# A change to a kernel

A Trainium2 kernel in Tile for eight cores. Each change is traced through the code before it is run; then its result is given, and at the end why.

## The inputs

From the reference program:

~~~python
kernel_name = 'mk_prb_d1_jaxref_r4_6976b7'
~~~

The reference program's inputs, by name, type and shape, before any split over the cores:

~~~text
L0_attn_x: bfloat16 [4, 2048, 256]
L0_attn_Wq: bfloat16 [256, 1024]
L0_attn_Wk: bfloat16 [256, 1024]
L0_attn_Wv: bfloat16 [256, 512]
L0_attn_conv_q: bfloat16 [1024, 4]
L0_attn_conv_k: bfloat16 [1024, 4]
L0_attn_conv_v: bfloat16 [512, 4]
L0_attn_Wb: bfloat16 [256, 8]
L0_attn_Wa: bfloat16 [256, 8]
L0_attn_A_log: bfloat16 [8]
L0_attn_dt_bias: bfloat16 [8]
L0_attn_Wg: bfloat16 [256, 512]
L0_attn_norm_w: bfloat16 [64]
L0_attn_Wo: bfloat16 [512, 256]
L0_ffn_Wg: bfloat16 [256, 8]
L0_ffn_W1: bfloat16 [8, 256, 512]
L0_ffn_b1: bfloat16 [8, 512]
L0_ffn_W2: bfloat16 [8, 512, 256]
L0_ffn_b2: bfloat16 [8, 256]
~~~

## The kernel

This version passes the check below.

~~~python
import concourse.bass as bass
import concourse.tile as tile
from concourse import mybir
from concourse.kernels.custom_comms.mesh import tile_mesh_allgather_device
F32 = mybir.dt.float32
BF16 = mybir.dt.bfloat16
F16 = mybir.dt.float16
I32 = mybir.dt.int32
AF = mybir.ActivationFunctionType
OP = mybir.AluOpType
AX = mybir.AxisListType
P = 128
NT = 16
NG = 4
H = 4
DV = 64
E = 4
LEVELS = (2, 4, 8, 16, 32, 64)
def input_shard_spec():
    b = ("core_a", "core_b")
    return {
        "L0_attn_x": (b, None, None),
        "L0_attn_Wq": (None, "hbm"),
        "L0_attn_Wk": (None, "hbm"),
        "L0_attn_Wv": (None, "hbm"),
        "L0_attn_conv_q": ("hbm", None),
        "L0_attn_conv_k": ("hbm", None),
        "L0_attn_conv_v": ("hbm", None),
        "L0_attn_Wb": (None, "hbm"),
        "L0_attn_Wa": (None, "hbm"),
        "L0_attn_A_log": ("hbm",),
        "L0_attn_dt_bias": ("hbm",),
        "L0_attn_Wg": (None, "hbm"),
        "L0_attn_Wo": ("hbm", None),
        "L0_ffn_W1": ("hbm", None, None),
        "L0_ffn_b1": ("hbm", None),
        "L0_ffn_W2": ("hbm", None, None),
        "L0_ffn_b2": ("hbm", None),
    }
def bc(ap, axis, n):
    a = ap.unsqueeze(axis)
    shape = list(a.shape)
    shape[axis] = n
    return a.to_broadcast(shape)
def kernel(tc, ins, outs):
    nc = tc.nc
    ins = {k: v[tuple(slice(None) for _ in v.shape)] for k, v in ins.items()}
    out = outs[0]
    V, S, G, PE = nc.vector, nc.scalar, nc.gpsimd, nc.tensor
    x_d = ins["L0_attn_x"]
    pid = V.partition_id()
    hoff = V.snap((pid % 2) * E)
    from contextlib import ExitStack
    with ExitStack() as st:
        cst = st.enter_context(tc.sbuf_pool(name="cst", bufs=1))
        wk = st.enter_context(tc.sbuf_pool(name="wk", bufs=2))
        ps = st.enter_context(tc.psum_pool(name="ps", bufs=1))
        late = st.enter_context(tc.sbuf_pool(name="late", bufs=1))
        wsrc_cm = tc.sbuf_pool(name="wsrc", bufs=1)
        wsrc = wsrc_cm.__enter__()
        setup_cm = tc.sbuf_pool(name="setup", bufs=1)
        su = setup_cm.__enter__()
        def psum(tag, shape, dt=F32, bufs=2):
            return ps.tile(shape, dt, name=tag, tag=tag, bufs=bufs)
        x_sb = cst.tile([P, NT, 256], BF16, name="x_sb")
        xr = x_d[0].rearrange("(n p) d -> p n d", p=P)
        for g in range(NG):
            (nc.sync if g % 2 == 0 else nc.scalar).dma_start(
                out=x_sb[:, 4 * g:4 * g + 4, :], in_=xr[:, 4 * g:4 * g + 4, :])
        def load_conv(nm):
            nc.scalar.dma_start(out=wraw[nm][:], in_=ins["L0_attn_W" + nm].rearrange("(k p) c -> p k c", p=P))
            nc.scalar.dma_start(out=cwb[nm][:], in_=ins["L0_attn_conv_" + nm].partition_broadcast(P))
        wsm = cst.tile([P, 2, 16], BF16, name="wsm")
        for i, (nm, c0, c1) in enumerate((("L0_ffn_Wg", 0, 8), ("L0_attn_Wb", 8, 12), ("L0_attn_Wa", 12, 16))):
            nc.sync.dma_start(out=wsm[:, :, c0:c1], in_=ins[nm].rearrange("(k p) c -> p k c", p=P))
        dtb = cst.tile([P, H], BF16, name="dtb")
        nc.sync.dma_start(out=dtb[:], in_=ins["L0_attn_dt_bias"].partition_broadcast(P))
        alog = cst.tile([P, H], BF16, name="alog")
        nc.sync.dma_start(out=alog[:], in_=ins["L0_attn_A_log"].partition_broadcast(P))
        wraw, cwb = {}, {}
        for nm, n, tg in (("k", 512, "b"), ("v", 256, "s"), ("q", 512, "b")):
            wraw[nm] = wsrc.tile([P, 2, n], BF16, name="wraw" + nm, tag="wraw" + tg)
            cwb[nm] = wsrc.tile([P, n, 4], BF16, name="cwb" + nm, tag="cwb" + tg)
        load_conv("k")
        load_conv("v")
        wg = cst.tile([P, 2, 256], BF16, name="wg")
        nc.sync.dma_start(out=wg[:], in_=ins["L0_attn_Wg"].rearrange("(k p) c -> p k c", p=P))
        wo_raw = su.tile([P, 2, 256], BF16, name="wo_raw")
        nc.sync.dma_start(out=wo_raw[:], in_=ins["L0_attn_Wo"].rearrange("(k p) c -> p k c", p=P))
        nw = cst.tile([P, 1], BF16, name="nw")
        for r in range(2):
            nc.sync.dma_start(out=nw[64 * r:64 * r + 64, :], in_=ins["L0_attn_norm_w"].unsqueeze(1))
        w1 = cst.tile([P, E, 2, 512], BF16, name="w1")
        w2 = cst.tile([P, E, 4, 256], BF16, name="w2")
        for e in range(E):
            nc.sync.dma_start(out=w1[:, e], in_=ins["L0_ffn_W1"][e].rearrange("(k p) c -> p k c", p=P))
            nc.sync.dma_start(out=w2[:, e], in_=ins["L0_ffn_W2"][e].rearrange("(k p) c -> p k c", p=P))
        b1r = su.tile([16, P], BF16, name="b1r")
        nc.sync.dma_start(out=b1r[:], in_=ins["L0_ffn_b1"].rearrange("e (m p) -> (e m) p", p=P))
        b2 = cst.tile([E, 256], BF16, name="b2")
        nc.sync.dma_start(out=b2[:], in_=ins["L0_ffn_b2"])
        i32f = cst.tile([P, P], F32, name="i32f")
        G.memset(i32f[:], 0.0)
        G.affine_select(out=i32f[:], in_=i32f[:], compare_op=OP.not_equal, fill=1.0, base=0,
                        pattern=[[-1, P]], channel_multiplier=1)
        ib = cst.tile([P, P], BF16, name="ib")
        G.tensor_copy(ib[:], i32f[:])
        ih = cst.tile([P, P], F16, name="ih")
        G.tensor_copy(ih[:], i32f[:])
        u128 = cst.tile([P, P], F32, name="u128")
        G.memset(u128[:], 1.0)
        G.affine_select(out=u128[:], in_=u128[:], compare_op=OP.is_ge, fill=0.0, base=0,
                        pattern=[[1, P]], channel_multiplier=-1)
        ones32 = cst.tile([P, P], F32, name="ones32")
        G.memset(ones32[:], 1.0)
        onesb = cst.tile([P, P], BF16, name="onesb")
        G.memset(onesb[:], 1.0)
        rev8 = cst.tile([P, 8], F32, name="rev8")
        for e in range(8):
            G.memset(rev8[:, e:e + 1], 8.0 - e)
        negm = cst.tile([P, P], BF16, name="negm")
        G.memset(negm[:], 0.0)
        G.affine_select(out=negm[:], in_=negm[:], compare_op=OP.is_ge, fill=-1e30, base=0,
                        pattern=[[1, P]], channel_multiplier=-1)
        wf = {}
        def fold(nm, n):
            wf[nm] = cst.tile([P, 2, 4, n], BF16, name="wf" + nm)
            for k in range(2):
                for j in range(4):
                    G.tensor_tensor(wf[nm][:, k, j, :], wraw[nm][:, k, :], cwb[nm][:, :, j], OP.mult)
        fold("k", 512)
        load_conv("q")
        fold("v", 256)
        fold("q", 512)
        def rsqrt(pool, xin, shape, tagp, iters=3):
            it = pool.tile(shape, I32, name=tagp + "i", tag=tagp + "i")
            y = pool.tile(shape, F32, name=tagp + "y", tag=tagp + "y")
            t = pool.tile(shape, F32, name=tagp + "t", tag=tagp + "t")
            V.tensor_scalar(it[:], xin.bitcast(I32), 1, None, OP.logical_shift_right)
            V.tensor_scalar(y[:].bitcast(I32), it[:], -1.0, float(0x5F3759DF), OP.mult, OP.add)
            for _ in range(iters):
                V.tensor_tensor(t[:], y[:], y[:], OP.mult)
                V.scalar_tensor_tensor(t[:], xin, -0.5, t[:], OP.mult, OP.mult)
                V.scalar_tensor_tensor(y[:], t[:], 1.5, y[:], OP.add, OP.mult)
            return y
        mv = cst.tile([P, NT, 2], F32, name="mv")
        xnT = cst.tile([P, 2, 3 + NT * P], BF16, name="xnT")
        G.memset(xnT[:, :, 0:3], 0.0)
        sm_ps = psum("pA", [P, NT, 16])
        for t in range(NT):
            bs = wk.tile([P, 6], F32, name="bs", bufs=4)
            V.bn_stats(bs[:], x_sb[:, t, :])
            V.bn_aggr(mv[:, t, :], bs[:])
        ve = su.tile([P, NT], F32, name="ve")
        V.tensor_scalar(ve[:], mv[:, :, 1], 1e-5, None, OP.add)
        rstd = rsqrt(cst, ve[:], [P, NT], "ln")
        nmr = su.tile([P, NT], F32, name="nmr")
        V.scalar_tensor_tensor(nmr[:], mv[:, :, 0], -1.0, rstd[:], OP.mult, OP.mult)
        for g in range(NG):
            xT = su.tile([P, 2, 512], BF16, name="xT", bufs=2)
            for k in range(2):
                pt = psum("pB", [P, 512], BF16)
                for i in range(4):
                    t = 4 * g + i
                    PE.transpose(pt[:, i * P:(i + 1) * P], x_sb[:, t, k * P:(k + 1) * P], ib[:])
                S.activation(xT[:, k, :], pt[:], AF.Copy)
            for i in range(4):
                t = 4 * g + i
                for k in range(2):
                    PE.matmul(sm_ps[:, t, :], xT[:, k, i * P:(i + 1) * P], wsm[:, k, :], start=(k == 0), stop=(k == 1))
        for g in range(NG):
            xns = []
            for i in range(4):
                t = 4 * g + i
                xn = su.tile([P, 256], BF16, name="xn", bufs=6)
                if i % 2 == 0:
                    V.tensor_scalar(xn[:], x_sb[:, t, :], mv[:, t, 0:1], rstd[:, t:t + 1], OP.subtract, OP.mult)
                else:
                    S.activation(xn[:], x_sb[:, t, :], AF.Identity, bias=nmr[:, t:t + 1], scale=rstd[:, t:t + 1])
                xns.append(xn)
            for k in range(2):
                pt = psum("pC", [P, 512], BF16, bufs=3)
                for i in range(4):
                    PE.transpose(pt[:, i * P:(i + 1) * P], xns[i][:, k * P:(k + 1) * P], ib[:])
                dst = xnT[:, k, 3 + g * 512:3 + (g + 1) * 512]
                if k == 0:
                    V.tensor_copy(dst, pt[:])
                else:
                    S.activation(dst, pt[:], AF.Copy)
        cs_ps = psum("pB", [P, 16])
        for k in range(2):
            PE.matmul(cs_ps[:], onesb[:], wsm[:, k, :], start=(k == 0), stop=(k == 1))
        csum = cst.tile([P, 16], F32, name="csum")
        V.tensor_copy(csum[:], cs_ps[:])
        z = cst.tile([P, NT, 16], F32, name="z")
        tmp = su.tile([P, NT, 16], F32, name="ztmp")
        V.tensor_tensor(tmp[:], bc(mv[:, :, 0], 2, 16), bc(csum[:], 1, NT), OP.mult)
        V.tensor_tensor(z[:], sm_ps[:], tmp[:], OP.subtract)
        V.tensor_tensor(z[:], z[:], bc(rstd[:], 2, 16), OP.mult)
        def sm(name, shape=None, pool=None):
            return (pool or su).tile(shape or [P, NT, H], F32, name=name)
        ab = sm("ab")
        V.scalar_tensor_tensor(ab[:], z[:, :, 8:12], -1.0, z[:, :, 8:12], OP.mult, OP.min)
        eb = sm("eb")
        S.activation(eb[:], ab[:], AF.Exp)
        nb = sm("nb")
        V.scalar_tensor_tensor(nb[:], z[:, :, 8:12], 0.0, eb[:], OP.is_ge, OP.max)
        V.tensor_scalar(eb[:], eb[:], 1.0, None, OP.add)
        V.reciprocal(eb[:], eb[:])
        beta = cst.tile([P, NT, H], F32, name="beta")
        V.tensor_tensor(beta[:], nb[:], eb[:], OP.mult)
        u = sm("u")
        V.tensor_tensor(u[:], z[:, :, 12:16], bc(dtb[:], 1, NT), OP.add)
        au = sm("au")
        V.scalar_tensor_tensor(au[:], u[:], -1.0, u[:], OP.mult, OP.min)
        yy = sm("yy")
        S.activation(yy[:], au[:], AF.Exp)
        ww = sm("ww")
        V.tensor_scalar(ww[:], yy[:], 1.0, None, OP.add)
        ln = sm("ln")
        S.activation(ln[:], ww[:], AF.Ln)
        wm = sm("wm")
        V.tensor_scalar(wm[:], ww[:], -1.0, None, OP.add)
        isz = sm("isz")
        V.tensor_scalar(isz[:], wm[:], 0.0, None, OP.is_equal)
        V.tensor_tensor(wm[:], wm[:], isz[:], OP.add)
        V.tensor_tensor(ln[:], ln[:], isz[:], OP.add)
        V.reciprocal(wm[:], wm[:])
        V.tensor_tensor(ln[:], ln[:], wm[:], OP.mult)
        V.tensor_tensor(ln[:], ln[:], yy[:], OP.mult)
        V.scalar_tensor_tensor(ln[:], u[:], 0.0, ln[:], OP.max, OP.add)
        ea = sm("ea", [P, H])
        S.activation(ea[:], alog[:], AF.Exp)
        gg = cst.tile([P, NT, H], F32, name="gg")
        V.scalar_tensor_tensor(gg[:], ln[:], -1.0, bc(ea[:], 1, NT), OP.mult, OP.mult)
        ggf = gg[:].rearrange("p n h -> p (n h)")
        gc_ps = psum("pB", [P, 64])
        PE.matmul(gc_ps[:], u128[:], ggf, start=True, stop=True)
        gcum = cst.tile([P, 64], F32, name="gcum")
        V.tensor_copy(gcum[:], gc_ps[:])
        ngc = cst.tile([P, 64], F32, name="ngc")
        V.tensor_scalar(ngc[:], gcum[:], -1.0, None, OP.mult)
        gt_ps = psum("pB", [P, 64])
        PE.matmul(gt_ps[:], ones32[:], ggf, start=True, stop=True)
        eG = cst.tile([P, NT, H], F32, name="eG")
        S.activation(eG[:].rearrange("p n h -> p (n h)"), gcum[:], AF.Exp)
        dec = cst.tile([P, NT, H], F32, name="dec")
        S.activation(dec[:].rearrange("p n h -> p (n h)"), gt_ps[:], AF.Exp)
        ed_t = sm("ed_t", [P, 64])
        V.tensor_tensor(ed_t[:], gt_ps[:], gcum[:], OP.subtract)
        V.tensor_scalar(ed_t[:], ed_t[:], 0.0, None, OP.min)
        eD = cst.tile([P, NT, H], F32, name="eD")
        S.activation(eD[:].rearrange("p n h -> p (n h)"), ed_t[:], AF.Exp)
        D = cst.tile([P, NT, H, P], F16, name="D")
        for n in range(NT):
            dp = psum("pC", [P, H, P], bufs=3)
            for h in range(H):
                PE.matmul(dp[:, h, :], gg[:, n, h:h + 1].to_broadcast([P, P]), u128[:], start=True, stop=False)
                PE.matmul(dp[:, h, :], ib[:], negm[:], start=False, stop=True)
            for h in range(H):
                S.activation(D[:, n, h, :], dp[:, h, :], AF.Exp, bias=ngc[:, 4 * n + h:4 * n + h + 1])
        l = z[:, :, 0:8]
        def first_onehot(lv, tagp):
            m = sm(tagp + "m", [P, NT])
            V.tensor_reduce(m[:], lv, AX.X, OP.max)
            eq = sm(tagp + "eq", [P, NT, 8])
            V.tensor_tensor(eq[:], lv, bc(m[:], 2, 8), OP.is_equal)
            V.tensor_tensor(eq[:], eq[:], bc(rev8[:], 1, NT), OP.mult)
            mx = sm(tagp + "mx", [P, NT])
            V.tensor_reduce(mx[:], eq[:], AX.X, OP.max)
            V.tensor_tensor(eq[:], eq[:], bc(mx[:], 2, 8), OP.is_equal)
            return m, eq
        ma, oh1 = first_onehot(l, "r1")
        l2 = sm("l2", [P, NT, 8])
        V.scalar_tensor_tensor(l2[:], oh1[:], -1e30, l, OP.mult, OP.add)
        mb, oh2 = first_onehot(l2[:], "r2")
        dl = sm("dl", [P, NT])
        V.tensor_tensor(dl[:], mb[:], ma[:], OP.subtract)
        e2 = sm("e2", [P, NT])
        S.activation(e2[:], dl[:], AF.Exp)
        s1 = sm("s1", [P, NT])
        V.tensor_scalar(s1[:], e2[:], 1.0, None, OP.add)
        V.reciprocal(s1[:], s1[:])
        V.tensor_tensor(e2[:], e2[:], s1[:], OP.mult)
        sc8 = sm("sc8", [P, NT, 8])
        V.tensor_tensor(sc8[:], oh1[:], bc(s1[:], 2, 8), OP.mult)
        V.tensor_tensor(oh2[:], oh2[:], bc(e2[:], 2, 8), OP.mult)
        V.tensor_tensor(sc8[:], sc8[:], oh2[:], OP.add)
        sc = cst.tile([P, NT, E], F32, name="sc")
        V.tensor_copy(sc[:], sc8[:, :, bass.ds(hoff, E)])
        scb = sm("scb")
        scT = cst.tile([E, NT * P], BF16, name="scT")
        scbb = su.tile([P, NT, E], BF16, name="scbb")
        V.tensor_copy(scbb[:], sc[:])
        for g in range(NG):
            pt = psum("pB", [E, 512], BF16)
            for i in range(4):
                PE.transpose(pt[:, i * P:(i + 1) * P], scbb[:, 4 * g + i, :], ib[:])
            V.tensor_copy(scT[:, g * 512:(g + 1) * 512], pt[:])
        lm = cst.tile([P, len(LEVELS), 64], F32, name="lm")
        G.memset(lm[:], 1.0)
        for li, s in enumerate(LEVELS):
            v = lm[:, li, :].rearrange("p (m c) -> p m c", c=s)
            G.affine_select(out=v, in_=v, compare_op=OP.is_ge, fill=0.0, base=0,
                            pattern=[[-2 * s, 64 // s], [0, s]], channel_multiplier=1)
            G.affine_select(out=v, in_=v, compare_op=OP.is_ge, fill=0.0, base=s - 1,
                            pattern=[[2 * s, 64 // s], [0, s]], channel_multiplier=-1)
        m1f = su.tile([P, 64, 2], F32, name="m1f")
        G.memset(m1f[:], 0.0)
        G.affine_select(out=m1f[:, :, 0:1], in_=m1f[:, :, 0:1], compare_op=OP.not_equal, fill=1.0, base=-1,
                        pattern=[[-2, 64], [0, 1]], channel_multiplier=1)
        m1 = cst.tile([P, P], F16, name="m1")
        G.tensor_copy(m1[:], m1f[:].rearrange("p a b -> p (a b)"))
        b1c = cst.tile([P, 16], F32, name="b1c")
        pt = psum("pA", [P, 16], BF16)
        PE.transpose(pt[:], b1r[:], ib[:16, :16])
        V.tensor_copy(b1c[:], pt[:])
        wo = cst.tile([P, 2, 256], BF16, name="wo")
        nwf = cst.tile([P, 1], F32, name="nwf")
        V.tensor_copy(nwf[:], nw[:])
        V.tensor_scalar(wo[:], wo_raw[:], nwf[:], None, OP.mult)
        setup_cm.__exit__(None, None, None)
        wsrc_cm.__exit__(None, None, None)
        late2 = st.enter_context(tc.sbuf_pool(name="late2", bufs=1))
        NP = NT // 2
        d_phase = [True]
        pairs = {}
        faccs = {}
        S0 = wk.tile([P, H, DV], F32, name="Sd")
        G.memset(S0[:], 0.0)
        Sb0 = wk.tile([P, H, DV], BF16, name="Sb")
        G.memset(Sb0[:], 0.0)
        state = {"Sd": S0, "Sb": Sb0}
        def proj_steps(p):
            d = pairs.setdefault(p, {})
            t0 = p * 256
            steps = []
            def alloc():
                d["kq"] = late.tile([P, H, 2, 256], BF16, name="kq", bufs=3)
                d["vg"] = late.tile([P, 2, 2, 256], BF16, name="vg", bufs=4)
                d["sq"] = late.tile([P, H, 2, 256], BF16, name="sq", bufs=1)
            def qk(h):
                def f():
                    if h == 0:
                        alloc()
                    pp = psum("pA", [P, 2, 256])
                    for w, nm in ((0, "k"), (1, "q")):
                        n = 0
                        for k in range(2):
                            for j in range(4):
                                PE.matmul(pp[:, w, :], wf[nm][:, k, j, h * P:(h + 1) * P],
                                          xnT[:, k, t0 + j:t0 + j + 256], start=(n == 0), stop=(n == 7))
                                n += 1
                    S.activation(d["kq"][:, h], pp[:], AF.Silu)
                    G.tensor_tensor(d["sq"][:, h], d["kq"][:, h], d["kq"][:, h], OP.mult)
                return f
            def vgs(i):
                def f():
                    a0 = t0 + i * P
                    pp = psum("pA", [P, 2, 256])
                    n = 0
                    for k in range(2):
                        for j in range(4):
                            PE.matmul(pp[:, 0, :], xnT[:, k, a0 + j:a0 + j + P], wf["v"][:, k, j, :],
                                      start=(n == 0), stop=(n == 7))
                            n += 1
                    for k in range(2):
                        PE.matmul(pp[:, 1, :], xnT[:, k, a0 + 3:a0 + 3 + P], wg[:, k, :], start=(k == 0), stop=(k == 1))
                    S.activation(d["vg"][:, i], pp[:], AF.Silu)
                return f
            def norms():
                sl = slice(2 * p, 2 * p + 2)
                ss_ps = psum("pB", [P, 2, H, 2])
                for h in range(H):
                    for i in range(2):
                        for w in range(2):
                            PE.matmul(ss_ps[:, i, h, w:w + 1], d["sq"][:, h, w, i * P:(i + 1) * P], onesb[:, 0:1],
                                      start=True, stop=True)
                ss = wk.tile([P, 2, H, 2], F32, name="ss")
                V.tensor_scalar(ss[:], ss_ps[:], 1e-6, None, OP.add)
                rn = rsqrt(wk, ss[:], [P, 2, H, 2], "rn", 2)
                rk = rn[:, :, :, 0]
                d["rkc"] = wk.tile([P, 2, H], F32, name="rkc", bufs=3)
                V.tensor_copy(d["rkc"][:], rk)
                d["nbk"] = wk.tile([P, 2, H], F32, name="nbk", bufs=3)
                V.scalar_tensor_tensor(d["nbk"][:], rk, -1.0, beta[:, sl, :], OP.mult, OP.mult)
                d["nbe"] = wk.tile([P, 2, H], F32, name="nbe", bufs=4)
                V.tensor_tensor(d["nbe"][:], d["nbk"][:], eG[:, sl, :], OP.mult)
                d["rkd"] = wk.tile([P, 2, H], F32, name="rkd", bufs=4)
                V.tensor_tensor(d["rkd"][:], rk, eD[:, sl, :], OP.mult)
                d["sq_"] = wk.tile([P, 2, H], F32, name="sq_", bufs=4)
                V.tensor_scalar(d["sq_"][:], rn[:, :, :, 1], float(128 ** -0.5), None, OP.mult)
                d["cv"] = late.tile([P, 2, H, DV], BF16, name="cv", bufs=3)
                V.tensor_tensor(d["cv"][:], d["vg"][:, :, 0, :].rearrange("p n (h d) -> p n h d", h=H),
                                bc(beta[:, sl, :], 3, DV), OP.mult)
            for h in range(H):
                steps.append(qk(h))
            for i in range(2):
                steps.append(vgs(i))
            steps.append(norms)
            return steps
        def gram_steps(p):
            d = pairs[p]
            def start():
                kp = psum("pB", [P, 2, H, P], BF16)
                for i in range(2):
                    for h in range(H):
                        PE.transpose(kp[:, i, h, :], d["kq"][:, h, 0, i * P:(i + 1) * P], ib[:])
                d["kt"] = late.tile([P, 2, H, P], BF16, name="kt", bufs=3)
                S.activation(d["kt"][:], kp[:], AF.Copy)
                d["mp"] = late.tile([P, 2, H, 2, P], F16, name="mp", bufs=3)
                d["N"] = late.tile([P, 2, H, P], F16, name="N", bufs=2)
                d["T"] = late.tile([P, 2, H, P], F16, name="T", bufs=2)
                d["Vt"] = late.tile([P, 2, H, P], F16, name="Vt", bufs=3)
            def gram(i, hh):
                def f():
                    cs = slice(i * P, (i + 1) * P)
                    gp = psum("pC", [P, 2, 2, P], bufs=3)
                    for h2 in range(2):
                        h = 2 * hh + h2
                        PE.matmul(gp[:, h2], d["kq"][:, h, 0, cs], d["kq"][:, h, :, cs], start=True, stop=True)
                    for h2 in range(2):
                        h = 2 * hh + h2
                        V.scalar_tensor_tensor(d["mp"][:, i, h], gp[:, h2], d["rkc"][:, i, h:h + 1],
                                               bc(D[:, 2 * p + i, h, :], 1, 2), OP.mult, OP.mult)
                return f
            def nstep(i):
                def f():
                    ap_ = psum("pC", [P, H, P], bufs=3)
                    for h in range(H):
                        PE.matmul(ap_[:, h, :], d["mp"][:, i, h, 0, :], ih[:], start=True, stop=True)
                    V.tensor_tensor(d["N"][:, i], ap_[:], bc(d["nbk"][:, i, :], 2, P), OP.mult)
                    T = d["T"]
                    G.tensor_tensor(T[:, i], d["N"][:, i], bc(m1[:], 1, H), OP.mult)
                    G.tensor_tensor(T[:, i], T[:, i], bc(ih[:], 1, H), OP.add)
                return f
            def vstep(i):
                def f():
                    vp = psum("pC", [P, H, P], bufs=3)
                    for h in range(H):
                        PE.matmul(vp[:, h, :], d["T"][:, i, h, :], ih[:], start=True, stop=True)
                    S.activation(d["Vt"][:, i], vp[:], AF.Copy)
                return f
            return [start] + [gram(i, hh) for i in range(2) for hh in range(2)] + \
                [nstep(0), nstep(1), vstep(0), vstep(1)]
        def inv_steps(p):
            d = pairs[p]
            steps = []
            def lv(ap, s):
                return ap.rearrange("p (m r c) -> p m r c", r=2, c=s)
            def ystep(li, s):
                def f():
                    yp = psum("pC", [P, 8, 64], bufs=3)
                    for x in range(8):
                        i, h = divmod(x, H)
                        PE.matmul(yp[:, x, :].rearrange("p (m c) -> p m c", c=s), d["N"][:, i, h, :],
                                  lv(d["Vt"][:, i, h, :], s)[:, :, 1, :], start=True, stop=True)
                    d["Y"] = wk.tile([P, 8, 64], F16, name="Y")
                    V.tensor_tensor(d["Y"][:], yp[:], bc(lm[:, li, :], 1, 8), OP.mult)
                return f
            def wstep(li, s):
                def f():
                    wp = psum("pC", [P, 8, 64], bufs=3)
                    for x in range(8):
                        i, h = divmod(x, H)
                        PE.matmul(wp[:, x, :].rearrange("p (m c) -> p m c", c=s), ih[:],
                                  lv(d["Vt"][:, i, h, :], s)[:, :, 1, :], start=True, stop=False)
                        PE.matmul(wp[:, x, :], d["T"][:, i, h, :], d["Y"][:, x, :], start=False, stop=True)
                    odd = d["Vt"][:].rearrange("p i h (m r c) -> p (i h m) r c", r=2, c=s)[:, :, 1, :]
                    S.activation(odd, wp[:].rearrange("p x (m c) -> p (x m) c", c=s), AF.Copy)
                return f
            def tstep(li, s):
                def f():
                    tp = psum("pC", [P, 8, 64], bufs=3)
                    for x in range(8):
                        i, h = divmod(x, H)
                        PE.matmul(tp[:, x, :].rearrange("p (m c) -> p m c", c=s), d["Vt"][:, i, h, :],
                                  lv(ih[:], s)[:, :, 0, :], start=True, stop=True)
                    ev = d["T"][:].rearrange("p i h (m r c) -> p (i h m) r c", r=2, c=s)[:, :, 0, :]
                    tv = tp[:].rearrange("p x (m c) -> p (x m) c", c=s)
                    if li % 2 == 0:
                        V.tensor_copy(ev, tv)
                    else:
                        S.activation(ev, tv, AF.Copy)
                return f
            for li, s in enumerate(LEVELS):
                steps.append(ystep(li, s))
                steps.append(wstep(li, s))
                if s < 64:
                    steps.append(tstep(li, s))
            return steps
        def chain_steps(p):
            d = pairs[p]
            steps = []
            def one(i):
                n = 2 * p + i
                cs = slice(i * P, (i + 1) * P)
                c = {}
                def s1():
                    if i == 0:
                        d["o4"] = late2.tile([P, 2, H, DV], F32, name="o4", bufs=2)
                    kqp = psum("pD", [P, 2, H, DV], bufs=1)
                    for w in range(2):
                        for h in range(H):
                            PE.matmul(kqp[:, w, h, :], d["kq"][:, h, w, cs], state["Sb"][:, h, :], start=True, stop=True)
                    rt = wk.tile([P, H, DV], F32, name="rt")
                    V.tensor_tensor(rt[:], kqp[:, 0], bc(d["nbe"][:, i, :], 2, DV), OP.mult)
                    c["R"] = wk.tile([P, H, DV], BF16, name="R")
                    V.tensor_tensor(c["R"][:], rt[:], d["cv"][:, i], OP.add)
                    c["oq"] = wk.tile([P, H, DV], F32, name="oq")
                    V.tensor_tensor(c["oq"][:], kqp[:, 1], bc(eG[:, n, :], 2, DV), OP.mult)
                def s2():
                    up = psum("pD", [P, H, DV], bufs=1)
                    for h in range(H):
                        PE.matmul(up[:, h, :], d["Vt"][:, i, h, :], c["R"][:, h, :], start=True, stop=True)
                    if n < NT - 1:
                        c["U2"] = wk.tile([P, H, DV], BF16, name="U2")
                        V.tensor_tensor(c["U2"][:], up[:], bc(d["rkd"][:, i, :], 2, DV), OP.mult)
                    c["U"] = wk.tile([P, H, DV], BF16, name="U")
                    S.activation(c["U"][:], up[:], AF.Copy)
                def s3():
                    so = psum("pD", [P, 2, H, DV], bufs=1)
                    if n < NT - 1:
                        for h in range(H):
                            PE.matmul(so[:, 0, h, :], d["kt"][:, i, h, :], c["U2"][:, h, :], start=True, stop=True)
                        Sb = wk.tile([P, H, DV], BF16, name="Sb")
                        V.tensor_tensor(Sb[:], so[:, 0], state["Sd"][:], OP.add)
                        if n < NT - 2:
                            S32 = wk.tile([P, H, DV], F32, name="S32")
                            V.tensor_tensor(S32[:], so[:, 0], state["Sd"][:], OP.add)
                            Sd = wk.tile([P, H, DV], F32, name="Sd")
                            G.tensor_tensor(Sd[:], S32[:], bc(dec[:, n + 1, :], 2, DV), OP.mult)
                            state["Sd"] = Sd
                        state["Sb"] = Sb
                    for h in range(H):
                        PE.matmul(so[:, 1, h, :], d["mp"][:, i, h, 1, :], c["U"][:, h, :], start=True, stop=True)
                    V.tensor_tensor(d["o4"][:, i], c["oq"][:], so[:, 1], OP.add)
                return [s1, s2, s3]
            return one(0) + one(1)
        def out_steps(p):
            d = pairs[p]
            def o1():
                o4 = d["o4"][:].rearrange("p n h d -> p (n h) d")
                o2 = late2.tile([P, 8, DV], F32, name="o2", bufs=1)
                G.tensor_tensor(o2[:], o4, o4, OP.mult)
                gt = late2.tile([P, 8, DV], F32, name="gt", bufs=2)
                G.tensor_tensor(gt[:].rearrange("p (n h) d -> p n (h d)", n=2),
                                d["o4"][:].rearrange("p n h d -> p n (h d)"), d["vg"][:, :, 1, :], OP.mult)
                os_ = wk.tile([P, 8], F32, name="os_")
                V.tensor_reduce(os_[:], o2[:], AX.X, OP.add)
                sqf = d["sq_"][:].rearrange("p n h -> p (n h)")
                va = wk.tile([P, 8], F32, name="va")
                V.tensor_tensor(va[:], sqf, sqf, OP.mult)
                V.tensor_tensor(va[:], va[:], os_[:], OP.mult)
                V.tensor_scalar(va[:], va[:], 1.0 / 64, 1e-5, OP.mult, OP.add)
                yv = rsqrt(wk, va[:], [P, 8], "on", 2)
                fv = wk.tile([P, 8], F32, name="fv")
                V.tensor_tensor(fv[:], yv[:], sqf, OP.mult)
                d["og"] = late2.tile([P, 2, 256], BF16, name="og", bufs=2)
                V.tensor_tensor(d["og"][:].rearrange("p n (h d) -> p (n h) d", h=H), gt[:], bc(fv[:], 2, DV), OP.mult)
            def o2_():
                pt = psum("pB", [P, 2, 2, P], BF16)
                for i in range(2):
                    for k in range(2):
                        PE.transpose(pt[:, i, k, :], d["og"][:, i, k * P:(k + 1) * P], ib[:])
                ot = late2.tile([P, 2, 2, P], BF16, name="ot", bufs=2)
                S.activation(ot[:], pt[:], AF.Copy)
                part = d["part"] = late2.tile([P, 2, 256], BF16, name="part", bufs=2)
                pp = psum("pB", [P, 2, 256])
                for i in range(2):
                    n = 2 * p + i
                    PE.matmul(pp[:, i, :], scT[:, n * P:(n + 1) * P], b2[:], start=True, stop=False)
                    for k in range(2):
                        PE.matmul(pp[:, i, :], ot[:, i, k, :], wo[:, k, :], start=False, stop=(k == 1))
                o = 2 * (p % 2)
                V.tensor_tensor(part[:], pp[:], faccs[p // 2][:, o:o + 2, :], OP.add)
            def exch():
                every = late2.tile([P, 8, 512], BF16, name="every")
                tile_mesh_allgather_device(tc, every[:], d["part"][:].rearrange("p n d -> p (n d)"), "R p f -> S p R f",
                                           replica_groups=[list(range(8))])
                for b in range(4):
                    res = late2.tile([P, 2, 256], BF16, name="res", bufs=2)
                    V.tensor_tensor(res[:].rearrange("p n d -> p (n d)"), every[:, 2 * b, :], every[:, 2 * b + 1, :], OP.add)
                    nc.sync.dma_start(out=out[b].rearrange("(n p) d -> p n d", p=P)[:, 2 * p:2 * p + 2, :], in_=res[:])
            return [o1, o2_, exch]
        def ffn_steps(g):
            steps = []
            def first(e, c):
                def f():
                    if e == 0:
                        faccs[g] = late.tile([P, 4, 256], F32, name="facc", bufs=3)
                    c["hT"] = late.tile([P, 4, 512], BF16, name="hT", bufs=2)
                    for m in range(4):
                        hstep(e, c, m)
                return f
            def hstep(e, c, m):
                pp = psum("pA", [P, 512])
                for k in range(2):
                    PE.matmul(pp[:], w1[:, e, k, m * P:(m + 1) * P],
                              xnT[:, k, 3 + g * 512:3 + (g + 1) * 512], start=(k == 0), stop=(k == 1))
                if m % 4 != 3 and not d_phase[0]:
                    S.activation(c["hT"][:, m, :], pp[:], AF.Relu, bias=b1c[:, e * 4 + m:e * 4 + m + 1])
                else:
                    V.tensor_scalar(c["hT"][:, m, :], pp[:], b1c[:, e * 4 + m:e * 4 + m + 1], 0.0, OP.add, OP.max)
            def ystep(e, c, ii):
                def f():
                    yp = psum("pB", [P, 2, 256])
                    for i2 in range(2):
                        i = 2 * ii + i2
                        n = 4 * g + i
                        for m in range(4):
                            PE.matmul(yp[:, i2, :], c["hT"][:, m, i * P:(i + 1) * P], w2[:, e, m, :],
                                      start=(m == 0), stop=(m == 3))
                    for i2 in range(2):
                        n = 4 * g + 2 * ii + i2
                        fa = faccs[g][:, 2 * ii + i2, :]
                        if e == 0:
                            xh = wk.tile([P, 256], BF16, name="xh")
                            G.tensor_scalar(xh[:], x_sb[:, n, :], 0.5, 0.0, OP.mult, OP.add)
                            V.scalar_tensor_tensor(fa, yp[:, i2], sc[:, n, e:e + 1], xh[:], OP.mult, OP.add)
                        else:
                            V.scalar_tensor_tensor(fa, yp[:, i2], sc[:, n, e:e + 1], fa, OP.mult, OP.add)
                return f
            for e in range(E):
                c = {}
                steps.append(first(e, c))
                steps.append(ystep(e, c, 0))
                steps.append(ystep(e, c, 1))
            return steps
        def merge(*lists):
            pos = []
            for li, l in enumerate(lists):
                for i, f in enumerate(l):
                    pos.append(((i + 0.5) / len(l), li, i, f))
            for _, _, _, f in sorted(pos, key=lambda v: v[:3]):
                f()
        ffn = [f for g in range(NG) for f in ffn_steps(g)]
        NF = len(ffn)
        PRO = 24
        merge(ffn[:12])
        d_phase[0] = False
        merge(proj_steps(0) + gram_steps(0), ffn[12:PRO])
        done = PRO
        for s in range(NP + 1):
            lists = []
            if s >= 1:
                lists.append(chain_steps(s - 1) + out_steps(s - 1))
            if s < NP:
                lists.append(inv_steps(s))
            if s + 1 < NP:
                a = proj_steps(s + 1)
                lists.append(a + gram_steps(s + 1))
            nxt = min(NF, PRO + (NF - PRO) * (s + 1) // (NP - 1))
            if nxt > done:
                lists.append(ffn[done:nxt])
                done = nxt
            merge(*lists)
~~~

## The check

Each version is built for the chip and then run in the instruction-level simulator with its race detector on. The run must end, and the outputs must be finite and agree with the reference within bounds. A version can fail by a data race, a semaphore race, a deadlock, NaN or inf, wrong values, a read of memory that it has not written, or a refusal by the build. The simulator fills memory that was never written with NaN and refuses most reads of bytes that still belong to an earlier tile. Tile gives a tile its slot at its first write; tiles of one tag take their slots in the order in which the code first writes them, while other ready work may be reordered; a deadlock over slots is found when the kernel is built.

## Change 1, to the kernel above

~~~diff
--- before.py
+++ after.py
@@ -122,6 +122,9 @@
         G.memset(negm[:], 0.0)
         G.affine_select(out=negm[:], in_=negm[:], compare_op=OP.is_ge, fill=-1e30, base=0,
                         pattern=[[1, P]], channel_multiplier=-1)
+        sel = cst.tile([96, 32], BF16, name="sel")
+        G.tensor_tensor(sel[:], ib[0:96, 0:32], ib[0:96, 32:64], OP.add)
+        G.tensor_tensor(sel[:], sel[:], ib[0:96, 64:96], OP.add)
         wf = {}
         def fold(nm, n):
             wf[nm] = cst.tile([P, 2, 4, n], BF16, name="wf" + nm)
@@ -252,13 +255,28 @@
         eD = cst.tile([P, NT, H], F32, name="eD")
         S.activation(eD[:].rearrange("p n h -> p (n h)"), ed_t[:], AF.Exp)
         D = cst.tile([P, NT, H, P], F16, name="D")
-        for n in range(NT):
-            dp = psum("pC", [P, H, P], bufs=3)
-            for h in range(H):
-                PE.matmul(dp[:, h, :], gg[:, n, h:h + 1].to_broadcast([P, P]), u128[:], start=True, stop=False)
-                PE.matmul(dp[:, h, :], ib[:], negm[:], start=False, stop=True)
-            for h in range(H):
-                S.activation(D[:, n, h, :], dp[:, h, :], AF.Exp, bias=ngc[:, 4 * n + h:4 * n + h + 1])
+        for half in range(2):
+            g3 = su.tile([P, 3, 32], F32, name="g3", bufs=2)
+            V.tensor_copy(g3[:], bc(ggf[:, 32 * half:32 * half + 32], 1, 3))
+            gt_ = psum("pC", [96, P], bufs=3)
+            PE.matmul(gt_[:], g3[:].rearrange("p r c -> p (r c)"), u128[:], start=True, stop=True)
+            parts = su.tile([96, P], BF16, name="parts", bufs=2)
+            rem = su.tile([96, P], F32, name="rem", bufs=2)
+            V.tensor_copy(parts[:], gt_[:])
+            V.tensor_tensor(rem[:], gt_[:], parts[:], OP.subtract)
+            for q in (32, 64):
+                V.tensor_copy(parts[q:q + 32, :], rem[q:q + 32, :])
+            V.tensor_tensor(rem[64:96, :], rem[64:96, :], parts[64:96, :], OP.subtract)
+            V.tensor_copy(parts[64:96, :], rem[64:96, :])
+            for n8 in range(8):
+                n = 8 * half + n8
+                dp = psum("pC", [P, H, P], bufs=3)
+                for h in range(H):
+                    c = 4 * n8 + h
+                    PE.matmul(dp[:, h, :], sel[:, c:c + 1].to_broadcast([96, P]), parts[:], start=True, stop=False)
+                    PE.matmul(dp[:, h, :], ib[:], negm[:], start=False, stop=True)
+                for h in range(H):
+                    S.activation(D[:, n, h, :], dp[:, h, :], AF.Exp, bias=ngc[:, 4 * n + h:4 * n + h + 1])
         l = z[:, :, 0:8]
         def first_onehot(lv, tagp):
             m = sm(tagp + "m", [P, NT])
@@ -298,17 +316,21 @@
                 PE.transpose(pt[:, i * P:(i + 1) * P], scbb[:, 4 * g + i, :], ib[:])
             V.tensor_copy(scT[:, g * 512:(g + 1) * 512], pt[:])
         lm = cst.tile([P, len(LEVELS), 64], F32, name="lm")
-        G.memset(lm[:], 1.0)
+        G.memset(lm[:], -1.0)
         for li, s in enumerate(LEVELS):
             v = lm[:, li, :].rearrange("p (m c) -> p m c", c=s)
             G.affine_select(out=v, in_=v, compare_op=OP.is_ge, fill=0.0, base=0,
                             pattern=[[-2 * s, 64 // s], [0, s]], channel_multiplier=1)
             G.affine_select(out=v, in_=v, compare_op=OP.is_ge, fill=0.0, base=s - 1,
                             pattern=[[2 * s, 64 // s], [0, s]], channel_multiplier=-1)
+            G.affine_select(out=v, in_=v, compare_op=OP.not_equal, fill=1.0, base=-s,
+                            pattern=[[-2 * s, 64 // s], [-1, s]], channel_multiplier=1)
         m1f = su.tile([P, 64, 2], F32, name="m1f")
         G.memset(m1f[:], 0.0)
-        G.affine_select(out=m1f[:, :, 0:1], in_=m1f[:, :, 0:1], compare_op=OP.not_equal, fill=1.0, base=-1,
+        G.affine_select(out=m1f[:, :, 0:1], in_=m1f[:, :, 0:1], compare_op=OP.not_equal, fill=-1.0, base=-1,
                         pattern=[[-2, 64], [0, 1]], channel_multiplier=1)
+        G.affine_select(out=m1f[:], in_=m1f[:], compare_op=OP.not_equal, fill=1.0, base=0,
+                        pattern=[[-2, 64], [-1, 2]], channel_multiplier=1)
         m1 = cst.tile([P, P], F16, name="m1")
         G.tensor_copy(m1[:], m1f[:].rearrange("p a b -> p (a b)"))
         b1c = cst.tile([P, 16], F32, name="b1c")
@@ -382,10 +404,10 @@
                 rk = rn[:, :, :, 0]
                 d["rkc"] = wk.tile([P, 2, H], F32, name="rkc", bufs=3)
                 V.tensor_copy(d["rkc"][:], rk)
-                d["nbk"] = wk.tile([P, 2, H], F32, name="nbk", bufs=3)
-                V.scalar_tensor_tensor(d["nbk"][:], rk, -1.0, beta[:, sl, :], OP.mult, OP.mult)
+                d["bk"] = wk.tile([P, 2, H], F32, name="bk", bufs=3)
+                V.tensor_tensor(d["bk"][:], rk, beta[:, sl, :], OP.mult)
                 d["nbe"] = wk.tile([P, 2, H], F32, name="nbe", bufs=4)
-                V.tensor_tensor(d["nbe"][:], d["nbk"][:], eG[:, sl, :], OP.mult)
+                V.scalar_tensor_tensor(d["nbe"][:], d["bk"][:], -1.0, eG[:, sl, :], OP.mult, OP.mult)
                 d["rkd"] = wk.tile([P, 2, H], F32, name="rkd", bufs=4)
                 V.tensor_tensor(d["rkd"][:], rk, eD[:, sl, :], OP.mult)
                 d["sq_"] = wk.tile([P, 2, H], F32, name="sq_", bufs=4)
@@ -409,7 +431,7 @@
                 d["kt"] = late.tile([P, 2, H, P], BF16, name="kt", bufs=3)
                 S.activation(d["kt"][:], kp[:], AF.Copy)
                 d["mp"] = late.tile([P, 2, H, 2, P], F16, name="mp", bufs=3)
-                d["N"] = late.tile([P, 2, H, P], F16, name="N", bufs=2)
+                d["M"] = late.tile([P, 2, H, P], F16, name="M", bufs=2)
                 d["T"] = late.tile([P, 2, H, P], F16, name="T", bufs=2)
                 d["Vt"] = late.tile([P, 2, H, P], F16, name="Vt", bufs=3)
             def gram(i, hh):
@@ -429,10 +451,10 @@
                     ap_ = psum("pC", [P, H, P], bufs=3)
                     for h in range(H):
                         PE.matmul(ap_[:, h, :], d["mp"][:, i, h, 0, :], ih[:], start=True, stop=True)
-                    V.tensor_tensor(d["N"][:, i], ap_[:], bc(d["nbk"][:, i, :], 2, P), OP.mult)
-                    T = d["T"]
-                    G.tensor_tensor(T[:, i], d["N"][:, i], bc(m1[:], 1, H), OP.mult)
-                    G.tensor_tensor(T[:, i], T[:, i], bc(ih[:], 1, H), OP.add)
+                    M, T = d["M"], d["T"]
+                    V.tensor_tensor(M[:, i], ap_[:], bc(d["bk"][:, i, :], 2, P), OP.mult)
+                    G.tensor_tensor(M[:, i], M[:, i], bc(ih[:], 1, H), OP.add)
+                    G.tensor_tensor(T[:, i], M[:, i], bc(m1[:], 1, H), OP.mult)
                 return f
             def vstep(i):
                 def f():
@@ -453,7 +475,7 @@
                     yp = psum("pC", [P, 8, 64], bufs=3)
                     for x in range(8):
                         i, h = divmod(x, H)
-                        PE.matmul(yp[:, x, :].rearrange("p (m c) -> p m c", c=s), d["N"][:, i, h, :],
+                        PE.matmul(yp[:, x, :].rearrange("p (m c) -> p m c", c=s), d["M"][:, i, h, :],
                                   lv(d["Vt"][:, i, h, :], s)[:, :, 1, :], start=True, stop=True)
                     d["Y"] = wk.tile([P, 8, 64], F16, name="Y")
                     V.tensor_tensor(d["Y"][:], yp[:], bc(lm[:, li, :], 1, 8), OP.mult)
@@ -463,9 +485,7 @@
                     wp = psum("pC", [P, 8, 64], bufs=3)
                     for x in range(8):
                         i, h = divmod(x, H)
-                        PE.matmul(wp[:, x, :].rearrange("p (m c) -> p m c", c=s), ih[:],
-                                  lv(d["Vt"][:, i, h, :], s)[:, :, 1, :], start=True, stop=False)
-                        PE.matmul(wp[:, x, :], d["T"][:, i, h, :], d["Y"][:, x, :], start=False, stop=True)
+                        PE.matmul(wp[:, x, :], d["T"][:, i, h, :], d["Y"][:, x, :], start=True, stop=True)
                     odd = d["Vt"][:].rearrange("p i h (m r c) -> p (i h m) r c", r=2, c=s)[:, :, 1, :]
                     S.activation(odd, wp[:].rearrange("p x (m c) -> p (x m) c", c=s), AF.Copy)
                 return f
@@ -583,25 +603,26 @@
                     V.tensor_tensor(res[:].rearrange("p n d -> p (n d)"), every[:, 2 * b, :], every[:, 2 * b + 1, :], OP.add)
                     nc.sync.dma_start(out=out[b].rearrange("(n p) d -> p n d", p=P)[:, 2 * p:2 * p + 2, :], in_=res[:])
             return [o1, o2_, exch]
-        def ffn_steps(g):
+        def ffn_steps(g, i0=0, ni=4):
             steps = []
             def first(e, c):
                 def f():
-                    if e == 0:
+                    if e == 0 and i0 == 0:
                         faccs[g] = late.tile([P, 4, 256], F32, name="facc", bufs=3)
                     c["hT"] = late.tile([P, 4, 512], BF16, name="hT", bufs=2)
                     for m in range(4):
                         hstep(e, c, m)
                 return f
             def hstep(e, c, m):
-                pp = psum("pA", [P, 512])
+                pp = psum("pA", [P, ni * P])
+                a0 = 3 + (4 * g + i0) * P
                 for k in range(2):
                     PE.matmul(pp[:], w1[:, e, k, m * P:(m + 1) * P],
-                              xnT[:, k, 3 + g * 512:3 + (g + 1) * 512], start=(k == 0), stop=(k == 1))
+                              xnT[:, k, a0:a0 + ni * P], start=(k == 0), stop=(k == 1))
                 if m % 4 != 3 and not d_phase[0]:
-                    S.activation(c["hT"][:, m, :], pp[:], AF.Relu, bias=b1c[:, e * 4 + m:e * 4 + m + 1])
+                    S.activation(c["hT"][:, m, 0:ni * P], pp[:], AF.Relu, bias=b1c[:, e * 4 + m:e * 4 + m + 1])
                 else:
-                    V.tensor_scalar(c["hT"][:, m, :], pp[:], b1c[:, e * 4 + m:e * 4 + m + 1], 0.0, OP.add, OP.max)
+                    V.tensor_scalar(c["hT"][:, m, 0:ni * P], pp[:], b1c[:, e * 4 + m:e * 4 + m + 1], 0.0, OP.add, OP.max)
             def ystep(e, c, ii):
                 def f():
                     yp = psum("pB", [P, 2, 256])
@@ -609,7 +630,7 @@
                         i = 2 * ii + i2
                         n = 4 * g + i
                         for m in range(4):
-                            PE.matmul(yp[:, i2, :], c["hT"][:, m, i * P:(i + 1) * P], w2[:, e, m, :],
+                            PE.matmul(yp[:, i2, :], c["hT"][:, m, (i - i0) * P:(i - i0 + 1) * P], w2[:, e, m, :],
                                       start=(m == 0), stop=(m == 3))
                     for i2 in range(2):
                         n = 4 * g + 2 * ii + i2
@@ -624,8 +645,8 @@
             for e in range(E):
                 c = {}
                 steps.append(first(e, c))
-                steps.append(ystep(e, c, 0))
-                steps.append(ystep(e, c, 1))
+                for ii in range(i0 // 2, (i0 + ni) // 2):
+                    steps.append(ystep(e, c, ii))
             return steps
         def merge(*lists):
             pos = []
@@ -634,13 +655,12 @@
                     pos.append(((i + 0.5) / len(l), li, i, f))
             for _, _, _, f in sorted(pos, key=lambda v: v[:3]):
                 f()
-        ffn = [f for g in range(NG) for f in ffn_steps(g)]
-        NF = len(ffn)
-        PRO = 24
-        merge(ffn[:12])
+        ffn = [f for g in range(NG - 1) for f in ffn_steps(g)] + ffn_steps(NG - 1, 0, 2) + ffn_steps(NG - 1, 2, 2)
+        ends = [16, 20, 24, 28, 32, 36, 40, 46, 52]
+        merge(ffn[:8])
         d_phase[0] = False
-        merge(proj_steps(0) + gram_steps(0), ffn[12:PRO])
-        done = PRO
+        merge(proj_steps(0) + gram_steps(0), ffn[8:16])
+        done = 16
         for s in range(NP + 1):
             lists = []
             if s >= 1:
@@ -650,7 +670,7 @@
             if s + 1 < NP:
                 a = proj_steps(s + 1)
                 lists.append(a + gram_steps(s + 1))
-            nxt = min(NF, PRO + (NF - PRO) * (s + 1) // (NP - 1))
+            nxt = ends[min(s + 1, 8)]
             if nxt > done:
                 lists.append(ffn[done:nxt])
                 done = nxt
~~~

### Trace

1. The hunks in order.
 - `sel` [96,32] BF16 is added in `cst`.
 - The D loop becomes two halves with `g3`, `gt_` (tag pC, 3 slots), `parts`, `rem` in `su`, and K=96 matmuls.
 - `lm` becomes -1 plus a diagonal of 1; `m1` becomes -1 on the subdiagonal plus 1 on the diagonal.
 - `nbk` is replaced by positive `bk`, and `nbe` takes the sign.
 - `N` becomes `M`, same shape and bufs; `M` gets `ih` added and `T = M*m1`.
 - `ystep` reads `M`; `wstep` drops the identity matmul.
 - `ffn_steps` takes `i0, ni`; the last group splits into two halves; the schedule uses `ends`.

2. `sel`: three 32-column slices of `ib[0:96]` are added, so `sel[p,c]` is 1 where p mod 32 equals c. `ib` is written by GpSimd earlier, and all operands are SBUF. The second add reads `sel` in place on the same partitions, and Tile tracks the dependency. Legal.

3. Does the split cumsum give the old D? `gt_` [96,128] holds three copies of the cumulative sums of 32 columns. `parts` rows 0..31 are bf16(x). `rem` is x - bf16(x) in every row, rows 32..63 take bf16(rem), and rows 64..95 take the residue after that: `rem[64:96] - parts[64:96]`, after `parts[64:96]` was set to bf16(rem). Starts 32 and 64 match between the inputs, and only `gt_` is in PSUM. The matmul with `sel[:, c]` sums rows c, c+32, c+64, where c = 4*n8+h. For half 1, n8 7, h 3: c=31, global column 63 = 4*15+3, matching `ngc`. About 24 bits survive. Each `dp` slice finishes its two matmuls before the next slice's `start`, so clearing the bank's bits harms nothing. D stands as before.

4. Space in bytes with 32-byte rounding: cst 84480, wk 16960, late 80896, wsrc 9216, su 18144, of which `g3`, `parts`, `rem` are 2304. The sum is 209696. The Trainium skill gives about 208 KiB usable, 212992. It fits, with about 3,100 left. PSUM keeps 2+2+3+1 = 8 banks.

5. FFN schedule: steps are 3*12 + 8 + 8 = 52 = `ends[8]`. At s=3 `out_steps(2)` needs group 1, 24 steps; `ends[3]` is 28. At s=5 36 are needed and `ends[5]` is 36. At s=7 pair 6 needs the first half of group 3, 44 steps; `ends[7]` is 46. At s=8 52 are done. Half 2 keeps `faccs[3]` because `i0` is 2. `hT` columns 0:256 are written and `(i - i0)` reads 0..1. `facc` for group 3 takes group 0's slot, last read by pair 1 at s=2. Nothing is unwritten or stuck here.

6. `nbe` = -bk*eG equals the old product. No reader of `nbk` or `d["N"]` remains: `nstep` uses `bk` and `ystep` uses `M`.

7. The inverse. `ap_` is the transpose of `mp[..., 0, :]`. Is its diagonal zero? `negm` keeps 0 where j - p >= 0, so the diagonal survives and D there is exp(0) = 1. `gram` applies the same D to k and q through `bc(D[...], 1, 2)`. Hence the diagonal of `ap_` is |k|^2 * rk, and after `bk` = rk*beta it is beta, nonzero.
 The old code ended with `T = N*m1 + ih`, where `m1` held only subdiagonal ones, so T had a diagonal of 1 and N's diagonal never reached the masked Y.
 Now `M = bk*ap_ + ih` has diagonal 1+beta, and `T = M*m1` with 1 on the diagonal keeps 1+beta. The base blocks should have 1.

8. Does a later step cancel that? The new diagonal of `lm`, at p = 2sm + s + c, passes (M^T Vt)[p,p]. M is lower and Vt upper triangular, so this is M[p,p]*Vt[p,p]. With unit diagonals it would be 1, and `wstep` would return Vt's odd block. With a = 1+beta it is a*v, and the single matmul in `wstep` returns T[p,p]*a*v. So nothing cancels; each odd level multiplies.

9. Follow the powers of a. Start v=a, T=a. An odd level gives v := T*a*v. An even level, through `tstep`, sets T := v. Column 127 is odd at all six levels: exponents 1, 3, 5, 7, 9, 11, 13. A column odd, odd, even, odd, odd, odd goes 1, 3, 5, then T=5, then 11, 17, 23. Several columns of each 128 reach 23.
 With beta 0.5, a^13 is about 195 and a^23 about 11200. With beta above about 0.62, a^23 passes 65504, the F16 limit, and `Vt` is F16. `beta` is a sigmoid of a token-dependent logit, and there are 16 chunks times 4 heads, each with several such columns.

10. What follows? An inf in `Vt` enters `up`. `U` then meets `mp[..., 1, :]`, whose upper part is exactly zero from D, and 0*inf is NaN. Even without that, `U2` feeds the state with a gain of up to thousands per chunk over 15 chunks, unless decay suppresses it. The exact spread of the logits is not printed, so finite but wrong output remains possible. Norms over `o4` remove one common scale, not the token-wise one.

11. Forecast. The data orders, slots, space and FFN indices close. The diagonal of `M` is wrong on every schedule, so a pass is not expected. The geometric growth through six F16 levels makes overflow, then NaN through the zeros of `mp`, the likelier first failure; plain wrong values are the alternative if beta stays close to 0.5 and decay is strong.

Verdict before the run: it produces NaN or inf (chance of passing: 4 in 100).

### Result

The version produced NaN or inf.

~~~text
concourse.bass_interp.WorkerFailure: Worker process crashed during simulation: 1 (exit code 1), 2 (exit code 1), 3 (exit code 1), 4 (exit code 1), 5 (exit code 1), 6 (exit code 1), 7 (exit code 1), 8 (exit code 1)
Worker 1 raised bass_rust.NonfiniteError: the PE array's copy of I-1686's weights has 26 nonfinite elements, 0.15869140625%
(The other workers' errors are in this exception's `raised`, and on stderr.)
~~~

## Trying a fix

Step 7 found this fault: `M` reaches `ystep` with diagonal 1+beta. The 26 nonfinite weights are 0.15869140625% of 128*128 = 16384, likely a `Vt` or `T` block grown as in step 9; I-1686 has no printed line. The repair must make that diagonal exactly 1 without touching the query half of `mp`, which needs its diagonal.

~~~diff
--- before.py
+++ after.py
@@ -454,5 +454,6 @@
                     M, T = d["M"], d["T"]
                     V.tensor_tensor(M[:, i], ap_[:], bc(d["bk"][:, i, :], 2, P), OP.mult)
-                    G.tensor_tensor(M[:, i], M[:, i], bc(ih[:], 1, H), OP.add)
+                    G.affine_select(out=M[:, i], in_=M[:, i], compare_op=OP.not_equal, fill=1.0, base=0,
+                                    pattern=[[0, H], [-1, P]], channel_multiplier=1)
                     G.tensor_tensor(T[:, i], M[:, i], bc(m1[:], 1, H), OP.mult)
                 return f
~~~

The select writes 1 wherever partition equals column in each head and keeps the rest. `T` then starts with diagonal 1, the `lm` diagonal picks 1*1, and `wstep` returns the odd block of `Vt` unchanged beside the new product. One Pool instruction replaces one, with no new tile, so space stays at 209696. The risks are a refusal of an F16 select with a zero step, or rounding that differs from the old sum; both look small. Chance of passing: 90 in 100.

The patched version passed the check.

The pass confirms that a unit diagonal in `M` is enough for the change's scheme, and that the F16 select with a zero step builds; the patched version was not run on a chip. It cures the fault and keeps every part of the change: one Pool instruction replaces another, with no tile or wait added. No other printed place adds an identity over a live diagonal. Which block held the nonfinite weights stays likely only.

## Why change 1 failed

The rule comes from the code: `lm` now keeps in the odd rows of `Y` the product of the diagonals of `M` and `Vt`, and `wstep` rebuilds the odd block of `Vt` as the rows of `T` scaled by that product. The rebuilt block is right only if the product is 1, so `M` needs a unit diagonal. In the passing kernel `N` carried -beta there, but `m1` held only the subdiagonal and `lm` masked the odd rows, so it was never used. On a chip the same arithmetic yields a wrong inverse, whether or not it overflows.

The trace in hindsight. The forecast was right, by the real cause. Steps 7 to 9 decided it, and their exponents, the value of about 11200 and the limit at beta about 0.62 recount correctly.

Step 10 is false in "whose upper part is exactly zero from D": `negm` keeps j >= p, so the strictly lower part of `mp` is zero. Its NaN route through `U` was likely not what stopped the run: the message reports nonfinite weights, and `Vt` or `T` are loaded as weights before `U` exists. Its remark that the norms over `o4` leave the token-wise scale is wrong as written: `os_` is summed per token and head, so each output row loses its own scale, and only the unequal factors of the tokens mixed within a row remain.

The space total, 209696 bytes, and the `ends` counts agree with the code, and the patched version's pass shows no second fault behind the first. The result settles that values did become nonfinite; it does not show the spread of the logits.

To carry over. When an identity is folded into a matrix by an add, check that the diagonal beneath is zero, or that no result depends on it; a diagonal that the earlier masks hid becomes live once the masks gain diagonal entries.
